# A change to a kernel

A Trainium2 kernel in raw Bass. Each change is traced through the code before it is run; then its result is given, and at the end why.

## The inputs

From the reference program:

~~~python
kernel_name = 'mk_gnn_preln_d4_gnn_r64_a3c9f1'
~~~

The reference program's inputs, by name, type and shape:

~~~text
x: float32 [100000, 16]
src: int32 [50000]
dst: int32 [50000]
edge_attr_2: float32 [50000, 2]
edge_type_8: int32 [50000]
edge_weight: float32 [50000]
L0_gnn_weight: float32 [4, 4, 16, 16]
L1_gnn_pre_w1: float32 [16, 256]
L1_gnn_pre_b1: float32 [256]
L1_gnn_pre_w2: float32 [256, 256]
L1_gnn_pre_b2: float32 [256]
L1_gnn_conv_w: float32 [256, 256]
L1_gnn_conv_b: float32 [256]
L1_gnn_post_w1: float32 [512, 256]
L1_gnn_post_b1: float32 [256]
L1_gnn_post_w2: float32 [256, 16]
L1_gnn_post_b2: float32 [16]
L2_gnn_W1: float32 [8, 16, 32]
L2_gnn_root1: float32 [16, 32]
L2_gnn_b1: float32 [32]
L2_gnn_W2: float32 [8, 32, 16]
L2_gnn_root2: float32 [32, 16]
L2_gnn_b2: float32 [16]
~~~

## The kernel

This version passes the check below. Parts that the changes do not touch are left out, as marked.

~~~python
from contextlib import ExitStack
import concourse.bass as bass
from concourse import mybir
P = 128
NODES, EDGES, F, F2, HID, RELS, BASIS, STEPS = 100000, 50000, 16, 32, 256, 8, 4, 4
NODE_PARTS = 125
NODE_COLS = NODES // NODE_PARTS
COLS = 392
SLOTS = COLS * P
GROUP, RING = 8, 7
BODY = GROUP * RING
TURNS = COLS // BODY
FULL_PARTS = EDGES // COLS
REST = EDGES - FULL_PARTS * COLS
REC = 8
LO_BITS = 9
LO, HI = 1 << LO_BITS, 256
PAD_KEY = 196 << LO_BITS
# ... lines 19 to 24 left out
fp32, fp16, bf16, i32 = mybir.dt.float32, mybir.dt.float16, mybir.dt.bfloat16, mybir.dt.int32
# ... lines 26 to 28 left out
class Chain:
    def __init__(self, eng, sem, turn=None, per_turn=0, before=0):
        self.eng, self.sem, self.n = eng, sem, before
        self.turn, self.per_turn = turn, per_turn
    def do(self, ins):
        ins.then_inc(self.sem, 1)
        self.n += 1
        return self
    def sync(self):
        base = 0 if self.turn is None else self.turn * self.per_turn
        self.eng.wait_ge(self.sem, base + self.n)
class Phase:
    spent = []
    MOST = 32
    def __init__(self, nc, name):
        self.nc, self.name, self.ctx, self.own = nc, name, ExitStack(), []
# ... lines 45 to 51 left out
    def sb(self, name, shape, dt=fp32):
        return self.ctx.enter_context(self.nc.sbuf_tensor(f"{self.name}_{name}", shape, dt))
    def ps(self, name, shape, dt=fp32):
        return self.ctx.enter_context(self.nc.psum_tensor(f"{self.name}_{name}", shape, dt))
    def sem(self, name):
        sem = self.ctx.enter_context(self.nc.semaphore(f"{self.name}_{name}"))
        self.own.append(sem.num)
        return sem
    def block(self):
        return self.ctx.enter_context(self.nc.Block())
# ... lines 62 to 66 left out
        def _(sp):
            first = 0
            for n in range(1, len(nums) + 1):
                if n == len(nums) or nums[n] != nums[n - 1] + 1:
                    sp.sem_clear(range(nums[first], nums[n - 1] + 1))
                    first = n
class PoolRing:
    def __init__(self, ctx, nc, name="all"):
        self.sems = [ctx.enter_context(nc.semaphore(f"pool_dma_{name}{g}")) for g in range(RING)]
        self.before = [0] * RING
    def done(self, eng, slot, count):
        eng.wait_ge(self.sems[slot], self.before[slot] + count)
    def end_phase(self, slots, count):
        for g in slots:
            self.before[g] += count
def node_rows(dram):
    return dram.rearrange("(p j) f -> p (j f)", p=NODE_PARTS)
def node_dma(eng, out, in_, sem):
    eng.dma_start(out[0:112], in_[0:112]).then_inc(sem, 16)
    eng.dma_start(out[112:NODE_PARTS], in_[112:NODE_PARTS]).then_inc(sem, 16)
def turns(eng, body, count=TURNS):
# ... lines 88 to 90 left out
class NormSteps:
    def __init__(self, ph, nc, s, piece, add_table, out_table):
        N = NODE_PARTS
        self.nc, self.s, self.piece = nc, s, piece
        self.src = add_table
        self.dst = node_rows(out_table)
# ... lines 97 to 102 left out
        self.landed, self.used, self.own, self.centred, self.squared, self.varied, self.rooted, self.done, self.stored, self.tick = (
            ph.sem("norm_" + n) for n in ("landed", "used", "own", "centred", "squared", "varied", "rooted", "done", "stored", "tick"))
# ... lines 105 to 108 left out
    def store(self, sp, i):
        w = self.piece * F
        sp.wait_ge(self.done, i + 1)
        node_dma(sp, self.dst[:, bass.ds(i * w, w)], self.h[:], self.stored)
    def dve(self, dve, i):
# ... lines 114 to 127 left out
        def total():
# ... lines 129 to 131 left out
            dve.sem_inc(self.tick, 1)
            nc.vector.tensor_reduce(self.mean[:], by_node(x), AX, ALU.add).then_inc(self.own, 1)
        def centre():
            dve.wait_ge(self.own, OWN * i + 2)
            wait(dve, self.done, i)
# ... lines 137 to 146 left out
        def finish():
            dve.wait_ge(self.own, OWN * i + 7)
            wait(dve, self.stored, 32 * i)
            nc.vector.scalar_tensor_tensor(out=by_node(self.h[:]), in0=by_node(self.cent[:]), scalar=0.0,
                                           in1=spread(self.inv[:]), op0=ALU.max, op1=ALU.mult).then_inc(self.done, 1)
# ... lines 152 to 161 left out
        nc = self.nc
        def square():
            act.wait_ge(self.centred, i + 1)
            wait(act, self.varied, i)
            nc.scalar.activation(self.square[:], self.cent[:], ACT.Square).then_inc(self.squared, 1)
        def root():
            act.wait_ge(self.varied, i + 1)
            nc.scalar.activation(self.root[:], self.var[:], ACT.Sqrt).then_inc(self.rooted, 1)
        return [square, root]
def wait(eng, sem, value):
    if not isinstance(value, int) or value > 0:
        eng.wait_ge(sem, value)
def setup_phase(nc, d, s):
    with Phase(nc, "su") as ph:
        keys = {n: ph.sb(n, [P, COLS], i32) for n in ("src", "dst", "typ")}
        wts = ph.sb("wts", [P, COLS])
        attr = ph.sb("attr", [P, COLS, 2])
# ... lines 179 to 193 stand in the diff
            nc.gpsimd.affine_select(out=tri[:], in_=tri[:], compare_op=ALU.is_gt, fill=0.0,
# ... lines 195 to 263 stand in the diff
            c.do(nc.vector.tensor_reduce(any_fall[:], falls[:], AX, ALU.max))
            c.sync()
            nc.vector.tensor_copy(any16[:], any_fall[:]).then_inc(found, 1)
            dve.wait_ge(counted, 1)
            c.do(nc.vector.tensor_copy(flag[:], total_ps[0:1, 0:1]))
            c.sync()
        @block.tensor
        def _(pe):
            pe.wait_ge(found, 1)
            nc.tensor.matmul(total_ps[:, 0:1], s["ones16"][:], any16[:], start=True, stop=True).then_inc(counted, 1)
def histogram_phase(nc, s, name, rec, scratch):
    with Phase(nc, name) as ph:
        ki = ph.sb("ki", [P, COLS], i32)
        digit = {"lo": ph.sb("lo", [P, COLS], i32), "hi": ph.sb("hi", [P, COLS], i32)}
        part = {n: ph.sb(n, [P, COLS], i32) for n in ("lo_a", "lo_b", "hi_a", "hi_b")}
        width = {"lo_a": 16, "lo_b": 32, "hi_a": 16, "hi_b": 16}
        hot = {n: ph.sb(n + "_hot", [P, BODY, w], fp16) for n, w in width.items()}
        zero16 = ph.sb("zero16", [P, 32], fp16)
        count_ps = {n: ph.ps(n + "_count", [16, 512]) for n in ("lo", "hi")}
        count = {"lo": ph.sb("count_lo", [16, 32]), "hi": ph.sb("count_hi", [16, 16])}
        flat = {"lo": ph.sb("flat_lo", [P, LO]), "hi": ph.sb("flat_hi", [P, HI])}
        start = ph.sb("start", [P, LO])
        start_i = ph.sb("start_i", [P, LO], i32)
        each_i = ph.sb("each_i", [P, LO], i32)
        over_i = ph.sb("over_i", [P, LO], i32)
        hot_built, hot_used, counted, flattened = ph.sem("hot_built"), ph.sem("hot_used"), ph.sem("counted"), ph.sem("flattened")
        own, taken, peown = ph.sem("own"), ph.sem("taken"), ph.sem("peown")
        split = {"lo": 32, "hi": 16}
        block = ph.block()
        @block.vector
        def _(dve):
            c = Chain(dve, own)
            c.do(nc.vector.tensor_copy(ki[:], rec[:, :, 0]))
            c.do(nc.vector.memset(zero16[:], 0.0))
            c.sync()
            c.do(nc.vector.tensor_scalar(digit["lo"][:], ki[:], LO - 1, None, ALU.bitwise_and))
# ... lines 300 to 303 left out
            c.do(nc.vector.tensor_scalar(part["lo_a"][:], digit["lo"][:], 5, None, ALU.logical_shift_right))
            c.do(nc.vector.tensor_scalar(part["lo_b"][:], digit["lo"][:], 31, None, ALU.bitwise_and))
            c.do(nc.vector.tensor_scalar(part["hi_a"][:], digit["hi"][:], 4, None, ALU.logical_shift_right))
            c.do(nc.vector.tensor_scalar(part["hi_b"][:], digit["hi"][:], 15, None, ALU.bitwise_and))
# ... lines 308 to 317 left out
            dve.wait_ge(counted, 1)
# ... lines 319 to 334 left out
        def _(pe):
# ... lines 336 to 351 left out
            last.then_inc(counted, 1)
        @block.sync
        def _(sp):
            sp.wait_ge(taken, 2)
            sp.dma_start(scratch["lo"].rearrange("(a b) -> a b", a=16), count["lo"][:]).then_inc(peown, 16)
            sp.dma_start(scratch["hi"].rearrange("(a b) -> a b", a=16), count["hi"][:]).then_inc(peown, 16)
            sp.wait_ge(peown, 32)
            sp.dma_start(flat["lo"][:], scratch["lo"].partition_broadcast(P)).then_inc(flattened, 16)
            sp.dma_start(flat["hi"][:], scratch["hi"].partition_broadcast(P)).then_inc(flattened, 16)
            sp.wait_ge(flattened, 32)
def zero_tables(sp, s, zeroed):
    n = 0
    for table in s["zero_tables"]:
        rows = node_rows(table)
        piece = 3200 if rows.shape[1] % 3200 == 0 else 3400
        for a in range(0, rows.shape[1], piece):
            node_dma(sp, rows[:, a:a + piece], s["zero"][0:NODE_PARTS, 0:piece], zeroed)
            n += 32
    for row in s["zero_rows"]:
# ... lines 371 to 376 stand in the diff
        hot = ph.sb("hot", [P, NO, buckets], fp16)
        away = ph.sb("away", [P, 2, buckets], fp16)
        seen = ph.sb("seen", [P, NO, buckets], fp16)
        junk = ph.sb("junk", [P, NJ, buckets])
        digit = ph.sb("digit", [P, COLS // SHARE])
        rank = ph.sb("rank", [P, RING, GROUP])
        rank_i = ph.sb("rank_i", [P, GROUP], i32)
        row_i = ph.sb("row_i", [P, GROUP], i32)
        col_i = ph.sb("col_i", [P, GROUP], i32)
        place = ph.sb("place", [P, RING, GROUP], i32)
        data = ph.sb("data", [P, RING, GROUP * REC])
        sums = ph.ps("sums", [P, NO, 512])
        hot_by_act, hot_by_dve, seen_added = ph.sem("hot_by_act"), ph.sem("hot_by_dve"), ph.sem("seen_added")
        summed, rank_read = ph.sem("summed"), ph.sem("rank_read")
        away_ok, made = ph.sem("away_ok"), ph.sem("made")
        placed, staged, turn_sem, own = ph.sem("placed"), ph.sem("staged"), ph.sem("turn"), ph.sem("own")
        ring = s["ring"]
# ... lines 394 to 398 left out
        block = ph.block()
        def wait_hot(eng, t, k):
            if k % SHARE == SHARE - 1:
                eng.wait_ge(hot_by_dve, t * (BODY // SHARE) + k // SHARE + 1)
            else:
                eng.wait_ge(hot_by_act, t * (BODY // SHARE * (SHARE - 1)) + k // SHARE * (SHARE - 1) + k % SHARE + 1)
        @block.vector
        def _(dve):
# ... lines 407 to 446 left out
            def index_steps(c, t, g, j, first_turn):
                def whole():
                    if not first_turn:
                        ring.done(dve, g, 16 * GROUP * t)
                    dve.wait_ge(rank_read, t * BODY + j + 1)
                    if first:
                        c.do(nc.vector.tensor_copy(rank_i[:], rank[:, g, :]))
                    else:
                        nc.vector.tensor_copy(place[:, g, :], rank[:, g, :]).then_inc(placed, 1)
# ... lines 456 to 466 left out
        def _(pe):
            def sum_columns(t, first_turn):
                for k in range(BODY):
# ... lines 470 to 474 left out
                    dst = sums[:, b, 0:buckets]
                    nc.tensor.matmul(dst, s["ones16"][:], seen[:, b, :], start=True, stop=False)
                    nc.tensor.matmul(dst, s["earlier16"][:], hot[:, b, :], start=False, stop=True).then_inc(summed, 1)
            turns(pe, sum_columns)
        @block.scalar
        def _(act):
# ... lines 481 to 484 left out
            def columns(t, first_turn):
# ... lines 486 to 494 left out
                for n, k in enumerate(mine):
# ... lines 496 to 498 left out
                    if k % GROUP == 0:
                        if not first_turn:
                            ring.done(act, g, 16 * GROUP * t)
                        nc.scalar.copy(data[:, g, :].rearrange("p (k w) -> p k w", w=REC),
                                       rec[:, bass.ds(t * BODY + g * GROUP, GROUP), :]).then_inc(staged, 1)
# ... lines 504 to 513 left out
            def _(sp):
                aside(sp)
        if norm:
            @block.sync
            def _(sp):
                norm.store(sp, 0)
                turns(sp, lambda t, first: norm.store(sp, t + 1))
                sp.wait_ge(norm.stored, 32 * (TURNS + 1))
        @block.gpsimd
        def _(pool):
            def move(t, first_turn):
                for g in range(RING):
                    pool.wait_ge(placed, RING * t + g + 1)
                    pool.sem_inc(turn_sem, 1)
                    pool.wait_ge(staged, RING * t + g + 1)
                    pool.sem_inc(turn_sem, 1)
                    for k in range(GROUP):
                        pool.indirect_dma_start(
                            out=out, out_offset=bass.IndirectOffsetOnAxis(ap=place[:, g, k:k + 1], axis=0),
                            in_=data[:, g, k * REC:(k + 1) * REC], in_offset=None).then_inc(ring.sems[g], 16)
# ... lines 534 to 537 left out
def reload_phase(nc, s, name, rec, table):
    with Phase(nc, name) as ph:
        loaded, own = ph.sem("loaded"), ph.sem("own")
        ki = ph.sb("ki", [P, COLS], i32)
        block = ph.block()
        @block.sync
        def _(sp):
            sp.dma_start(rec[:], table.rearrange("(p j) w -> p j w", j=COLS)).then_inc(loaded, 16)
        @block.vector
        def _(dve):
            dve.wait_ge(loaded, 16)
            c = Chain(dve, own)
            c.do(nc.vector.tensor_copy(ki[:], rec[:, :, 0]))
            c.sync()
            c.do(nc.vector.tensor_scalar(ki[:], ki[:], LO_BITS, None, ALU.logical_shift_right))
            c.sync()
            c.do(nc.vector.tensor_scalar(s["minus_hi"][:], ki[:], -1.0, None, ALU.mult))
            c.sync()
def enter_phase(nc):
    with Phase(nc, "enter") as ph:
        entered = ph.sem("entered")
        block = ph.block()
        @block.sync
        def _(sp):
            sp.sem_inc(entered, 1)
        @block.gpsimd
        def _(pool):
            pool.wait_ge(entered, 1)
        @block.scalar
        def _(act):
            act.wait_ge(entered, 1)
        @block.vector
        def _(dve):
            dve.wait_ge(entered, 1)
        @block.tensor
        def _(pe):
            pe.wait_ge(entered, 1)
def sort_records(nc, s, n, rec, scratch, halfway, out, aside=None, normed=None):
# ... lines 576 to 579 left out
def order_phase(nc, s, name, table, o, payload):
    with Phase(nc, name) as ph:
        rec = ph.sb("rec", [P, COLS, REC])
        before, after = ph.sb("before", [P, REC]), ph.sb("after", [P, REC])
        key = o["key"]
# ... lines 585 to 587 left out
        cleared, loaded, own, flags, turned = (ph.sem(n) for n in ("cleared", "loaded", "own", "flags", "turned"))
        block = ph.block()
        rows = table.rearrange("(p j) w -> p j w", j=COLS)
        @block.sync
        def _(sp):
            sp.dma_start(rec[:], rows).then_inc(loaded, 16)
            sp.wait_ge(cleared, 2)
            sp.dma_start(before[1:P, :], rows[0:P - 1, COLS - 1, :]).then_inc(loaded, 16)
            sp.dma_start(after[0:P - 1, :], rows[1:P, 0, :]).then_inc(loaded, 16)
        @block.vector
        def _(dve):
            nc.vector.memset(before[:], -1.0).then_inc(cleared, 1)
            nc.vector.memset(after[:], -1.0).then_inc(cleared, 1)
            dve.wait_ge(loaded, 48)
# ... lines 602 to 605 left out
            c.do(nc.vector.tensor_copy(o["other"][:], rec[:, :, 1]))
# ... lines 607 to 621 left out
            dve.sem_inc(flags, 1)
# ... lines 623 to 627 left out
        def _(pe):
            pe.wait_ge(flags, 1)
            nc.tensor.transpose(flag_ps[:, 0, :], flag[:, 0, :], s["ident"][:])
            nc.tensor.transpose(flag_ps[:, 1, :], flag[:, 1, :], s["ident"][:]).then_inc(turned, 1)
# ... lines 632 to 636 left out
        before = 0.0 if first else msgs[:, bass.ds(t * BODY - 1, 1), f]
# ... lines 638 to 640 left out
def message_phase(nc, s, name, table, fin, o, wpad, weights, fout, msgs):
# ... lines 642 to 647 left out
    with Phase(nc, name) as ph:
        idx = ph.sb("idx", [P, RING, GROUP], i32)
        rows = ph.sb("rows", [P, RING, GROUP * fin])
# ... lines 651 to 655 left out
        bank_full, scaled, summed, tick = ph.sem("bank_full"), ph.sem("scaled"), ph.sem("summed"), ph.sem("tick")
        scanned, gather = ph.sem("scanned"), o["gather"]
        ring = s["ring"]
        block = ph.block()
        @block.gpsimd
        def _(pool):
            def fetch(t, first):
                for g in range(RING):
                    pool.wait_ge(staged, RING * t + g + 1)
                    pool.sem_inc(tick, 1)
                    if not first:
                        pool.wait_ge(turned, RING * (t - 1) + g + 1)
                        pool.sem_inc(tick, 1)
                    for k in range(GROUP):
                        pool.indirect_dma_start(
                            out=rows[:, g, k * fin:(k + 1) * fin], out_offset=None, in_=table,
                            in_offset=bass.IndirectOffsetOnAxis(ap=idx[:, g, k:k + 1], axis=0)).then_inc(ring.sems[g], 16)
# ... lines 673 to 694 left out
                        last = nc.tensor.transpose(rows_ps[:, n * P:(n + 1) * P], rows[:, g, n * P:(n + 1) * P], s["ident"][:])
# ... lines 696 to 728 left out
def carry_phase(nc, s, name, o, msgs, width):
    with Phase(nc, name) as ph:
# ... lines 731 to 735 left out
        own, scanned, turned, chained, back = (ph.sem(n) for n in ("own", "scanned", "turned", "chained", "back"))
        block = ph.block()
        w = width
        @block.vector
        def _(dve):
# ... lines 741 to 745 left out
            dve.sem_inc(scanned, 1)
# ... lines 747 to 751 left out
            dve.sem_inc(chained, 1)
# ... lines 753 to 760 left out
        def _(pe):
            pe.wait_ge(scanned, 1)
            nc.tensor.transpose(last_ps[0:w, 0:P], msgs[:, COLS - 1, 0:w], s["ident"][:]).then_inc(turned, 1)
            pe.wait_ge(chained, 1)
            nc.tensor.transpose(carry_ps[:, 0:w], carry_t[0:w, :], s["ident"][0:w, 0:w]).then_inc(back, 1)
def write_phase(nc, s, name, o, msgs, width, table, beside=None):
    with Phase(nc, name) as ph:
        idx = ph.sb("idx", [P, RING, GROUP], i32)
        data = ph.sb("data", [P, RING, GROUP * width])
        staged, tick = ph.sem("staged"), ph.sem("tick")
        ring = s["ring"]
        block = ph.block()
# ... lines 773 to 775 left out
        def _(act):
            def stage(t, first):
                for g in range(RING):
                    if not first:
                        ring.done(act, g, 16 * GROUP * t)
                    col = bass.ds(t * BODY + g * GROUP, GROUP)
                    nc.scalar.copy(idx[:, g, :], o["write"][:, col]).then_inc(staged, 1)
                    nc.scalar.copy(data[:, g, :].rearrange("p (k w) -> p k w", w=width), msgs[:, col, :]).then_inc(staged, 1)
            turns(act, stage)
        @block.gpsimd
        def _(pool):
            def put(t, first):
                for g in range(RING):
                    pool.wait_ge(staged, 2 * (RING * t + g + 1))
                    pool.sem_inc(tick, 1)
                    for k in range(GROUP):
                        pool.indirect_dma_start(
                            out=table, out_offset=bass.IndirectOffsetOnAxis(ap=idx[:, g, k:k + 1], axis=0),
                            in_=data[:, g, k * width:(k + 1) * width], in_offset=None,
                            bounds_check=NODES - 1, oob_is_err=False).then_inc(ring.sems[g], 16)
# ... lines 796 to 799 left out
def norm_phase(nc, s, name, add_table, out_table):
# ... lines 801 to 803 left out
    N = NODE_PARTS
    with Phase(nc, name) as ph:
# ... lines 806 to 811 left out
        own, centred, squared, varied, rooted, done = (ph.sem(n) for n in ("own", "centred", "squared", "varied", "rooted", "done"))
        landed = [ph.sem(f"landed{b}") for b in range(2)]
        stored = [ph.sem(f"stored{b}") for b in range(2)]
        used = ph.sem("used")
        block = ph.block()
        src = None if add_table is None else node_rows(add_table)
        dst = node_rows(out_table)
# ... lines 819 to 821 left out
        def _(sp):
            for i in range(NP):
                if src is not None:
                    if i >= 2:
                        sp.wait_ge(used, i - 1)
                    node_dma(sp, add[:, i % 2, :], src[:, i * PIECE * wa:(i + 1) * PIECE * wa], landed[i % 2])
        @block.vector
        def _(dve):
# ... lines 830 to 845 left out
            def scale(i):
# ... lines 847 to 861 left out
                if i >= 2:
                    dve.wait_ge(stored[i % 2], 32 * (i // 2))
# ... lines 864 to 866 left out
                nc.vector.scalar_tensor_tensor(out=res[:, :, 0:F], in0=by_node(cent[:, i % 2, :]), scalar=0.0,
                                               in1=spread(inv[:]), op0=ALU.max, op1=ALU.mult).then_inc(done, 1)
                dve.wait_ge(done, i + 1)
# ... lines 870 to 875 left out
        def _(act):
# ... lines 877 to 880 left out
            for i in range(NP):
# ... lines 882 to 885 left out
                act.wait_ge(done, i + 1)
                node_dma(act, dst[:, i * PIECE * wh:(i + 1) * PIECE * wh], h[:, i % 2, :], stored[i % 2])
            for b in range(2):
                act.wait_ge(stored[b], 32 * ((NP + 1 - b) // 2))
def basis_phase(nc, s, attr, basis, place):
    B = BASIS
    with Phase(nc, "hat") as ph:
# ... lines 893 to 897 left out
        own, set_, far, near = ph.sem("own"), ph.sem("set"), ph.sem("far"), ph.sem("near")
        block = ph.block()
        @block.vector
        def _(dve):
            dve.wait_ge(numbered, 1)
            nc.vector.tensor_copy(place, place_i[:])
            for u in range(B):
                nc.vector.memset(shift[:, u:u + 1], 1.0 - u * 2.0 / (B - 1)).then_inc(set_, 1)
            dve.wait_ge(near, 1)
            nc.vector.tensor_tensor(basis[:].rearrange("p e (u v) -> p e u v", v=B),
                                    hat[:, 0, :, :].unsqueeze(3).to_broadcast([P, COLS, B, B]),
                                    hat[:, 1, :, :].unsqueeze(2).to_broadcast([P, COLS, B, B]), ALU.mult).then_inc(own, 1)
            dve.wait_ge(own, 1)
        @block.gpsimd
        def _(pool):
            nc.gpsimd.iota(place_i[:], pattern=[[1, COLS]], base=1, channel_multiplier=COLS).then_inc(numbered, 1)
        @block.scalar
        def _(act):
            act.wait_ge(set_, B)
            for a in range(2):
                for u in range(B):
                    nc.scalar.activation(away[:, a, :, u], attr[:, :, a], ACT.Abs, bias=shift[:, u:u + 1]).then_inc(far, 1)
            act.wait_ge(far, 2 * B)
            nc.scalar.activation(hat[:], away[:], ACT.Relu, bias=s["ones"][:, 0:1], scale=-(B - 1) / 2.0).then_inc(near, 1)
def pad_phase(nc, name, tiles, places):
    with Phase(nc, name) as ph:
        zeroed, loaded = ph.sem("zeroed"), ph.sem("loaded")
        block = ph.block()
        @block.vector
        def _(dve):
            for tile in tiles:
                nc.vector.memset(tile, 0.0).then_inc(zeroed, 1)
        @block.sync
        def _(sp):
            sp.wait_ge(zeroed, len(tiles))
            for place, source in places:
                sp.dma_start(place, source).then_inc(loaded, 16)
            if places:
                sp.wait_ge(loaded, 16 * len(places))
def split_steps(nc, x, stack):
    part = lambda a, n: stack[:, :, a * F:(a + n) * F].rearrange("p c (n f) -> p c n f", f=F)
# ... lines 939 to 944 left out
class Split:
    def __init__(self, eng, own, done):
        self.eng, self.own, self.done = eng, own, done
    def start(self, steps, count):
        self.steps, self.count, self.n = steps, count, 0
    def step(self):
        last = len(self.steps) - 1
        wait(self.eng, self.own, last * self.count + self.n)
        ins = self.steps[self.n]()
        ins.then_inc(self.own if self.n < last else self.done, 1)
# ... lines 955 to 958 left out
def split_phase(nc, name, rows, width, loads, out, copies, ones=None):
    with Phase(nc, name) as ph:
        full = ph.sb("full", [rows, width])
        parts = ph.sb("parts", [rows, 3, width], bf16)
        loaded, own, split, laid = (ph.sem(n) for n in ("loaded", "own", "split", "laid"))
        block = ph.block()
        @block.sync
        def _(sp):
            for columns, source in loads:
                sp.dma_start(full[:, columns], source).then_inc(loaded, 16)
            sp.wait_ge(split, 1)
            for n in range(copies):
                sp.dma_start(out[rows * n:rows * (n + 1), :], parts[:, n % 3, :]).then_inc(laid, 16)
            sp.wait_ge(laid, 16 * copies)
        @block.vector
        def _(dve):
            if ones is not None:
                nc.vector.memset(ones, 1.0)
            dve.wait_ge(loaded, 16 * len(loads))
# ... lines 978 to 984 left out
            dve.sem_inc(split, 1)
def fold_phase(nc, s, d, w):
    H2 = HID // P
    with Phase(nc, "fold") as ph:
# ... lines 989 to 996 left out
        loaded, turned, copied, made, own = (ph.sem(n) for n in ("loaded", "turned", "copied", "made", "own"))
        block = ph.block()
# ... lines 999 to 1003 left out
        def _(sp):
            for tile, m in mats:
                sp.dma_start(tile, m.rearrange("(h p) o -> p h o", p=P)).then_inc(loaded, 16)
            for tile, v in vecs:
                for h in range(H2):
                    sp.dma_start(tile[:, h:h + 1], v[h * P:(h + 1) * P].rearrange("(p a) -> p a", a=1)).then_inc(loaded, 16)
            sp.wait_ge(loaded, 16 * (4 + 4 * H2))
# ... lines 1011 to 1015 left out
                    last = nc.tensor.transpose(turn_ps[:, k, i * P:(i + 1) * P], pre[:, i, k * P:(k + 1) * P], s["ident"][:])
# ... lines 1017 to 1031 left out
        def _(dve):
            dve.wait_ge(turned, 1)
            nc.vector.tensor_copy(pre_t[:], turn_ps[:]).then_inc(copied, 1)
            dve.wait_ge(made, 1)
            for m, n in enumerate(("msg", "self")):
                nc.vector.tensor_copy(w[n][:], prod_ps[n][:])
                nc.vector.tensor_tensor(w[n + "_b"][:], bias_ps[:, m * H2:(m + 1) * H2], bias[n][:], ALU.add)
def node_mlp_phase(nc, s, w, add_table, table, out, tiles, idx, edge_rows):
# ... lines 1040 to 1043 left out
    with Phase(nc, "nmlp") as ph:
        norm = NormSteps(ph, nc, s, R5 * NCHUNK, add_table, table)
        rows = norm.h[:].rearrange("p (k w) -> p k w", k=R5)
# ... lines 1047 to 1056 left out
        back, back_ok, tick = ph.sem("back"), ph.sem("back_ok"), ph.sem("tick")
        split, own = ph.sem("split"), ph.sem("own")
        idx_staged = ph.sem("idx_staged")
        ring = s["ring"]
        block = ph.block()
        dst = node_rows(out)
# ... lines 1063 to 1068 left out
        def _(sp):
            norm.load(sp, 0)
            norm.load(sp, 1)
            norm.store(sp, 0)
            def move(t):
                norm.load(sp, t + 1)
                norm.store(sp, t)
            with sp.Fori(1, NT - 1) as t:
                move(t)
            norm.store(sp, NT - 1)
            sp.wait_ge(norm.stored, 32 * NT)
# ... lines 1080 to 1122 left out
                    last = nc.tensor.transpose(back_ps[0:N, g * P:(g + 1) * P], res[:, g * N:(g + 1) * N], s["ident"][:])
# ... lines 1124 to 1262 left out
        made, out, landed, turned, own = (ph.sem(n) for n in ("made", "out", "landed", "turned", "own"))
        block = ph.block()
# ... lines 1265 to 1267 left out
            c.do(nc.vector.tensor_scalar(clamped[:], o["key"][:], float(NODES - 1), None, ALU.min))
# ... lines 1269 to 1277 left out
        def _(sp):
            sp.wait_ge(made, 1)
            for a, src in enumerate((o["other"], clamped, o["write"])):
                sp.dma_start(flats[a].rearrange("(p j) -> p j", j=COLS), src[:]).then_inc(out, 16)
            sp.dma_start(same_flat.rearrange("(p j) -> p j", j=COLS), same16[:]).then_inc(out, 16)
            sp.wait_ge(out, 64)
            for a in range(3):
                sp.dma_start(back[:, a, :, :], flats[a].rearrange("(b q p) -> q b p", q=Q, p=P)).then_inc(landed, 16)
            sp.wait_ge(landed, 48)
        @block.tensor
        def _(pe):
            pe.wait_ge(landed, 48)
            for a in range(3):
                for b in range(B):
                    last = nc.tensor.transpose(turned_ps[:, a, b * Q:(b + 1) * Q], back[:, a, b, :], s["ident"][0:Q, 0:Q])
            last.then_inc(turned, 1)
def edge_mlp_phase(nc, s, w, table, tiles, same_flat, out, idx, rows):
# ... lines 1295 to 1323 left out
    with Phase(nc, "emlp") as ph:
# ... lines 1325 to 1335 left out
        staged, tick, turned, rows_ok = ph.sem("staged"), ph.sem("tick"), ph.sem("turned"), ph.sem("rows_ok")
# ... lines 1337 to 1339 left out
        own = {n: ph.sem("own_" + n) for n in "mz"}
        ring = s["ring"]
        same_in = ph.sem("same_in")
        block = ph.block()
        side = {"m": 0, "z": 1}
        @block.sync
        def _(sp):
            def load(t, first):
                for b in range(2):
                    c = 2 * t + b
                    wait(sp, scanned, PIECES * c)
                    sp.dma_start(same[:], same_flat[bass.ds(c * E, E)].partition_broadcast(P)).then_inc(same_in, 16)
            turns(sp, load)
        @block.gpsimd
        def _(pool):
            def put(c, b):
                pool.wait_ge(back_ok, c + 1)
                pool.sem_inc(tick, 1)
                for k in range(CHUNK):
                    pool.indirect_dma_start(
                        out=out, out_offset=bass.IndirectOffsetOnAxis(ap=idx_out[:, b, k:k + 1], axis=0),
                        in_=res_rows[:, b, k * F:(k + 1) * F], in_offset=None,
                        bounds_check=NODES - 1, oob_is_err=False).then_inc(ring.sems[4 + b], 16)
            def fetch(kind, c, b):
                e = side[kind]
                pool.wait_ge(staged, c + 1)
                pool.sem_inc(tick, 1)
                if not isinstance(c, int) or c >= 2:
                    pool.wait_ge(split[kind], c - 1)
                    pool.sem_inc(tick, 1)
                for k in range(CHUNK):
                    pool.indirect_dma_start(
                        out=rows[:, b, e, k * F:(k + 1) * F], out_offset=None, in_=table,
                        in_offset=bass.IndirectOffsetOnAxis(ap=idx[:, b, e, k:k + 1], axis=0)).then_inc(ring.sems[2 * b + e], 16)
# ... lines 1374 to 1506 left out
        def _(dve):
# ... lines 1508 to 1587 left out
            dve.sem_inc(staged, 1)
# ... lines 1589 to 1598 left out
def count_beside(nc, s, o, kind, inverse, ph, block):
    R = RELS
    hot = ph.sb("hot", [P, COLS, R])
    seen = ph.sb("seen", [P, COLS, R])
    after = ph.sb("after", [P, COLS])
# ... lines 1604 to 1608 left out
    own, ready, turned, chained, back = (ph.sem("count_" + n) for n in ("own", "ready", "turned", "chained", "back"))
    @block.vector
    def _(dve):
# ... lines 1612 to 1616 left out
        c.do(nc.vector.tensor_scalar(in_last[:], o["key"][:], o["key"][:, COLS - 1:COLS], None, ALU.is_equal))
# ... lines 1618 to 1624 left out
        dve.sem_inc(ready, 1)
# ... lines 1626 to 1630 left out
        dve.sem_inc(chained, 1)
# ... lines 1632 to 1644 left out
        dve.sem_inc(ready, 1)
# ... lines 1646 to 1650 left out
        dve.sem_inc(chained, 1)
# ... lines 1652 to 1665 left out
    def _(pe):
        for n in range(2):
            pe.wait_ge(ready, n + 1)
            col = COLS - 1 if n == 0 else 0
            nc.tensor.transpose(edge_ps[:, 0:P], seen[:, col, :], s["ident"][:]).then_inc(turned, 1)
            pe.wait_ge(chained, n + 1)
            nc.tensor.transpose(carry_ps[:, 0:R], carry_t[:], s["ident"][0:R, 0:R]).then_inc(back, 1)
# ... lines 1673 to 1676 left out
        block = ph.block()
        @block.vector
        def _(dve):
            nc.vector.tensor_tensor(hot[:], s["iota"][:, 0:RELS].unsqueeze(1).to_broadcast([P, COLS, RELS]),
                                    kind[:].unsqueeze(2).to_broadcast([P, COLS, RELS]), ALU.is_equal).then_inc(hot_built, 1)
            dve.wait_ge(hot_built, 1)
            nc.vector.tensor_tensor(weights[:], hot[:], inverse[:].unsqueeze(2).to_broadcast([P, COLS, RELS]), ALU.mult)
def node_relation_phase(nc, s, w, table, agg, mid_table):
# ... lines 1685 to 1687 left out
    with Phase(nc, "nrel") as ph:
        rows = ph.sb("rows", [N, R5, W1])
# ... lines 1690 to 1698 left out
        mid_turned, mid_t_ok, out_made, out_ok, tick = (ph.sem(n) for n in ("mid_turned", "mid_t_ok", "out_made", "out_ok", "tick"))
        landed = [ph.sem(f"landed{k}") for k in range(R5)]
        ring = s["ring"]
        block = ph.block()
        src, agg_rows, dst = node_rows(table), node_rows(agg), node_rows(mid_table)
# ... lines 1704 to 1715 left out
        def _(sp):
            def load(t, first):
                for k in range(R5):
                    wait(sp, mid_sum, R5 * (t - 1) + k + 1)
                    node_dma(sp, rows[:, k, :], src[:, bass.ds((t * R5 + k) * W1, W1)], landed[k])
                    node_dma(sp, sums[:, k, :], agg_rows[:, bass.ds((t * R5 + k) * W2, W2)], landed[k])
            turns(sp, load, NT)
# ... lines 1723 to 1816 left out
        def _(pool):
            def store(t, first):
                for k in range(R5):
                    pool.wait_ge(mid_ok, R5 * t + k + 1)
                    pool.sem_inc(tick, 1)
                    pool.dma_start(dst[:, bass.ds((t * R5 + k) * W2, W2)], mid[:, k, :]).then_inc(ring.sems[k], 16)
            turns(pool, store, NT)
            for k in range(R5):
                ring.done(pool, k, 16 * NT)
    s["ring"].end_phase(range(5), 16 * (NODE_COLS // NCHUNK // 5))
def propagate_phase(nc, s, name, table, gather, weight, o, msgs, next_gather=None):
    width = F if next_gather is None else F + 1
    with Phase(nc, name) as ph:
        idx = ph.sb("idx", [P, RING, GROUP], i32)
        rows = ph.sb("rows", [P, RING, GROUP * width])
        staged, used, tick, scaled, scanned = (ph.sem(n) for n in ("staged", "used", "tick", "scaled", "scanned"))
        ring = s["ring"]
        block = ph.block()
        @block.gpsimd
        def _(pool):
            def fetch(t, first):
                for g in range(RING):
                    pool.wait_ge(staged, RING * t + g + 1)
                    pool.sem_inc(tick, 1)
                    if not first:
                        pool.wait_ge(used, RING * (t - 1) + g + 1)
                        pool.sem_inc(tick, 1)
                    for k in range(GROUP):
                        pool.indirect_dma_start(
                            out=rows[:, g, k * width:(k + 1) * width], out_offset=None, in_=table,
                            in_offset=bass.IndirectOffsetOnAxis(ap=idx[:, g, k:k + 1], axis=0)).then_inc(ring.sems[g], 16)
            turns(pool, fetch)
        @block.scalar
        def _(act):
            for g in range(RING):
                nc.scalar.copy(idx[:, g, :], gather[:, g * GROUP:(g + 1) * GROUP]).then_inc(staged, 1)
            def stage(t, first):
                for g in range(RING):
                    ring.done(act, g, 16 * GROUP * (t + 1))
                    nc.scalar.copy(idx[:, g, :], gather[:, bass.ds((t + 1) * BODY + g * GROUP, GROUP)]).then_inc(staged, 1)
            turns(act, stage)
# ... lines 1858 to 1872 left out
def keep_phase(nc, name, msgs, table):
    with Phase(nc, name) as ph:
        stored = ph.sem("stored")
        block = ph.block()
        @block.sync
        def _(sp):
            sp.dma_start(table[1:1 + SLOTS, :].rearrange("(p j) f -> p j f", j=COLS), msgs[:, :, 0:F]).then_inc(stored, 16)
            sp.wait_ge(stored, 16)
def finish_phase(nc, s, table, out):
    PARTS, N = 5, NODE_PARTS
    W = NODE_COLS * F // PARTS
    with Phase(nc, "fin") as ph:
        add = ph.sb("add", [N, PARTS, W])
        summed, stored = ph.sem("summed"), ph.sem("stored")
        landed = [ph.sem(f"landed{i}") for i in range(PARTS)]
        block = ph.block()
        src, dst = node_rows(table), node_rows(out)
        @block.sync
        def _(sp):
            for i in range(PARTS):
                node_dma(sp, add[:, i, :], src[:, i * W:(i + 1) * W], landed[i])
            for i in range(PARTS):
                sp.wait_ge(summed, i + 1)
                node_dma(sp, dst[:, i * W:(i + 1) * W], add[:, i, :], stored)
            sp.wait_ge(stored, 32 * PARTS)
        @block.vector
        def _(dve):
            for i in range(PARTS):
                dve.wait_ge(landed[i], 32)
                nc.vector.tensor_tensor(add[:, i, :], s["x"][0:N, i * W:(i + 1) * W], add[:, i, :], ALU.add).then_inc(summed, 1)
def graph_kernel(nc, d, out):
    ctx = ExitStack()
    internal = lambda name, shape, dt=fp32: nc.dram_tensor(name, shape, dt, kind="Internal").ap()
    tables = {n: internal("t_" + n, (NODES, w)) for n, w in
# ... lines 1907 to 1909 left out
    scratch = {"lo": internal("count_lo", (LO,)), "hi": internal("count_hi", (HI,))}
    sorted_once, sorted_src, sorted_dst = (internal(n, (SLOTS, REC)) for n in ("sorted_once", "sorted_src", "sorted_dst"))
    flats = [internal(f"flat{a}", (SLOTS,)) for a in range(3)]
    same_flat = internal("same_flat", (SLOTS,), bf16)
    with ctx:
        def sb(name, shape, dt=fp32, to=ctx):
            return to.enter_context(nc.sbuf_tensor(name, shape, dt))
        Phase.spent.clear()
        s = dict(ring=PoolRing(ctx, nc), ident=sb("ident", [P, P]), ident16=sb("ident16", [P, P], bf16), ones=sb("ones", [P, LO]), iota=sb("iota", [P, 32]), x=sb("x_nodes", [P, NODE_COLS * F]),
                 zero_tables=[tables[n] for n in ("agg0", "agg2", "agg3", "y4")], zero_rows=[t[0:1, :] for t in steps])
        s["place"] = sb("place", [P, NODE_COLS])
        orders = []
        for n in "ba":
            orders.append(dict(
                same=sb(n + "_same", [P, COLS]),
                first=sb(n + "_first", [P, COLS]), write=sb(n + "_write", [P, COLS]),
                gather=sb(n + "_gather", [P, COLS + BODY], i32), goes_on=sb(n + "_goes_on", [P, 1]),
                cross=sb(n + "_cross", [F2, P]), span=sb(n + "_span", [F2, P])))
        by_dst, by_src = orders
        weight = sb("weight", [P, COLS])
        kind, inverse = sb("kind", [P, COLS]), sb("inverse", [P, COLS])
        by_dst.update(key=sb("b_key", [P, COLS]), other=sb("b_other", [P, COLS]))
        early = ctx.enter_context(ExitStack())
        by_src.update(key=sb("a_key", [P, COLS], fp32, early), other=sb("a_other", [P, COLS], fp32, early))
        attr = sb("attr", [P, COLS, 2], fp32, early)
        with ExitStack() as part:
            t = lambda name, shape, dt=fp32: sb(name, shape, dt, part)
# ... lines 1937 to 1949 stand in the diff
                enter_phase(nc)
                sort_records(nc, dict(s, ring=PoolRing(ctx, nc, "general")), "b", s["rec_b"], scratch, sorted_once, sorted_dst)
        order_phase(nc, s, "order_a", sorted_src, by_src, [(weight[:], 2), (attr[:], (3, 5))])
        order_phase(nc, s, "order_b", sorted_dst, by_dst, [(kind[:], 2)])
        with ExitStack() as part:
            t = lambda name, shape, dt=fp32: sb(name, shape, dt, part)
            msgs = t("msgs0", [P, COLS, F + 1])
            half = part.enter_context(ExitStack())
            basis, wpad = sb("basis", [P, COLS, BASIS * BASIS], fp32, half), sb("wpad0", [P, 8, 256], fp32, half)
            basis_phase(nc, s, attr, basis, msgs[:, :, F])
            flat_w = d["L0_gnn_weight"].rearrange("u v i o -> i (u v) o")
            pad_phase(nc, "pad0", [wpad[:]],
                      [(wpad[F * q:F * (q + 1), q, :].rearrange("p (k o) -> p k o", o=F), flat_w) for q in range(8)])
            message_phase(nc, s, "msg0", tables["h0"], F, by_src, wpad, basis, F, msgs)
            half.close()
            carry_phase(nc, s, "scan0", by_src, msgs, F)
# ... lines 1966 to 1968 left out
        with ExitStack() as part:
            t = lambda name, shape, dt=fp32: sb(name, shape, dt, part)
# ... lines 1971 to 1975 left out
            for q in range(8):
                rows = slice(F * q, F * (q + 1))
                for h in range(2):
                    places.append((w["post_w2"][:, h, q, rows], d["L1_gnn_post_w2"][h * P:(h + 1) * P, :]))
                places.append((w["post_b2"][rows, :], d["L1_gnn_post_b2"].rearrange("(p a) -> p a", a=1)))
            pad_phase(nc, "pad1", [w["post_w2"][:]], places)
            split_phase(nc, "wsplit", F, HID, [(slice(0, HID), d["L1_gnn_pre_w1"])], w["stack"], 8)
            tiles = [t(f"tile_{a}", [P, COLS + BODY], i32) for a in ("src", "dst", "write")]
            tile_order_phase(nc, s, "tiles", by_dst, flats, same_flat, tiles)
            idx, edge_rows = t("edge_idx", [P, 2, 2, CHUNK], i32), t("edge_rows", [P, 2, 2, CHUNK * F])
# ... lines 1986 to 1988 left out
        with ExitStack() as part:
            t = lambda name, shape, dt=fp32: sb(name, shape, dt, part)
# ... lines 1991 to 2052 left out
~~~

## The check

Each version is built for the chip and then run in the instruction-level simulator with its race detector on. The run must end, and the outputs must be finite and agree with the reference within bounds. A version can fail by a data race, a semaphore race, a deadlock, NaN or inf, wrong values, a read of memory that it has not written, or a refusal by the build. The simulator fills memory that was never written with NaN and refuses most reads of bytes that still belong to an earlier tile.

## Change 1, to the kernel above

~~~diff
--- before.py
+++ after.py
@@ -179,15 +179,38 @@
         iota_i = ph.sb("iota_i", [P, LO], i32)
         row_i = ph.sb("row_i", [P, 1], i32)
         tri = ph.sb("tri", [P, P])
-        filled, loaded, masked = ph.sem("filled"), ph.sem("loaded"), ph.sem("masked")
-        own, vown = ph.sem("own"), ph.sem("vown")
-        block = ph.block()
+        filled, masked = ph.sem("filled"), ph.sem("masked")
+        loaded = {n: ph.sem("loaded_" + n) for n in ("src", "dst", "typ", "wts", "attr")}
+        ring = s["ring"]
+        rest = {n: g for g, n in enumerate(("after", "src", "dst", "typ", "wts", "attr"))}
+        own, vown, tick = ph.sem("own"), ph.sem("vown"), ph.sem("tick")
+        block = ph.block()
+        full = FULL_PARTS * COLS
+        flat = {"src": (keys["src"], d["src"]), "dst": (keys["dst"], d["dst"]), "typ": (keys["typ"], d["edge_type_8"]),
+                "wts": (wts, d["edge_weight"])}
+        ea = d["edge_attr_2"]
+        def whole(eng, n):
+            tile, dram = flat[n]
+            eng.dma_start(tile[0:FULL_PARTS, :], dram[0:full].rearrange("(p j) -> p j", j=COLS)).then_inc(loaded[n], 16)
         @block.gpsimd
         def _(pool):
             nc.gpsimd.memset(s["ident"][:], 0.0).then_inc(own, 1)
             nc.gpsimd.memset(tri[:], 1.0).then_inc(own, 1)
             nc.gpsimd.iota(iota_i[:], pattern=[[1, LO]], base=0, channel_multiplier=0).then_inc(masked, 1)
             nc.gpsimd.iota(row_i[:], pattern=[[0, 1]], base=0, channel_multiplier=1).then_inc(masked, 1)
+            for m, n in enumerate(("dst", "src", "typ", "wts")):
+                tile, dram = flat[n]
+                pool.wait_ge(filled, m + 2)
+                pool.sem_inc(tick, 1)
+                if m == 0:
+                    pool.dma_start(s["after"][FULL_PARTS - 1:FULL_PARTS, :],
+                                   d["dst"][full:full + 2].rearrange("(p j) -> p j", p=1)).then_inc(ring.sems[rest["after"]], 16)
+                pool.dma_start(tile[FULL_PARTS:FULL_PARTS + 1, 0:REST],
+                               dram[full:EDGES].rearrange("(p j) -> p j", p=1)).then_inc(ring.sems[rest[n]], 16)
+            pool.wait_ge(filled, 6)
+            pool.sem_inc(tick, 1)
+            pool.dma_start(attr[FULL_PARTS:FULL_PARTS + 1, 0:REST, :],
+                           ea[full:EDGES, :].rearrange("(p j) w -> p j w", p=1)).then_inc(ring.sems[rest["attr"]], 16)
             pool.wait_ge(own, 2)
             nc.gpsimd.affine_select(out=s["ident"][:], in_=s["ident"][:], compare_op=ALU.not_equal, fill=1.0,
                                     base=0, pattern=[[-1, P]], channel_multiplier=1).then_inc(masked, 1)
@@ -195,69 +218,77 @@
                                     base=0, pattern=[[1, P]], channel_multiplier=-1).then_inc(masked, 1)
         @block.vector
         def _(dve):
+            nc.vector.memset(s["after"][:], PAD_KEY).then_inc(filled, 1)
+            nc.vector.memset(keys["dst"][:], PAD_KEY).then_inc(filled, 1)
             nc.vector.memset(keys["src"][:], PAD_KEY).then_inc(filled, 1)
-            nc.vector.memset(keys["dst"][:], PAD_KEY).then_inc(filled, 1)
             nc.vector.memset(keys["typ"][:], 0).then_inc(filled, 1)
             nc.vector.memset(wts[:], 0.0).then_inc(filled, 1)
             nc.vector.memset(attr[:], 0.0).then_inc(filled, 1)
             c = Chain(dve, vown)
-            c.do(nc.vector.memset(s["zero"][:], 0.0))
+            c.do(nc.vector.memset(s["rec_b"][:], 0.0))
             c.do(nc.vector.memset(s["rec_a"][:], 0.0))
-            c.do(nc.vector.memset(s["rec_b"][:], 0.0))
             c.do(nc.vector.memset(s["ones16"][:], 1.0))
             c.do(nc.vector.memset(s["ones"][:], 1.0))
+            c.sync()
+            dve.wait_ge(loaded["dst"], 16)
+            ring.done(dve, rest["dst"], 16)
+            nc.vector.tensor_copy(s["rec_b"][:, :, 0], keys["dst"][:])
+            nc.vector.tensor_scalar(s["rec_a"][:, :, 1], keys["dst"][:], float(NODES - 1), None, ALU.min)
+            dve.wait_ge(loaded["src"], 16)
+            ring.done(dve, rest["src"], 16)
+            nc.vector.tensor_copy(s["rec_a"][:, :, 0], keys["src"][:])
+            nc.vector.tensor_scalar(s["rec_b"][:, :, 1], keys["src"][:], float(NODES - 1), None, ALU.min)
+            dve.wait_ge(loaded["typ"], 16)
+            ring.done(dve, rest["typ"], 16)
+            nc.vector.tensor_copy(s["rec_b"][:, :, 2], keys["typ"][:])
+            dve.wait_ge(loaded["wts"], 16)
+            ring.done(dve, rest["wts"], 16)
+            nc.vector.tensor_copy(s["rec_a"][:, :, 2], wts[:])
+            dve.wait_ge(loaded["attr"], 16)
+            ring.done(dve, rest["attr"], 16)
+            nc.vector.tensor_copy(s["rec_a"][:, :, 3:5], attr[:])
             dve.wait_ge(masked, 4)
             nc.vector.tensor_copy(s["row"][:], row_i[:])
             nc.vector.tensor_copy(s["ident16"][:], s["ident"][:])
             nc.vector.tensor_copy(s["iota"][:], iota_i[:, 0:32])
             nc.vector.tensor_copy(s["iota16"][:], iota_i[:])
             nc.vector.tensor_copy(s["earlier16"][:], tri[:])
-            dve.wait_ge(loaded, 16 * 12)
-            c.sync()
-            for rec, key, other in (("rec_a", "src", "dst"), ("rec_b", "dst", "src")):
-                nc.vector.tensor_copy(s[rec][:, :, 0], keys[key][:])
-                nc.vector.tensor_scalar(s[rec][:, :, 1], keys[other][:], float(NODES - 1), None, ALU.min)
-            nc.vector.tensor_copy(s["rec_a"][:, :, 2], wts[:])
-            nc.vector.tensor_copy(s["rec_a"][:, :, 3:5], attr[:])
-            nc.vector.tensor_copy(s["rec_b"][:, :, 2], keys["typ"][:])
+            nc.vector.memset(s["zero"][:], 0.0)
+            ring.done(dve, rest["after"], 16)
+        @block.scalar
+        def _(act):
+            act.wait_ge(filled, 6)
+            whole(act, "wts")
+            act.dma_start(attr[0:FULL_PARTS, :, :], ea[0:full, :].rearrange("(p j) w -> p j w", j=COLS)).then_inc(loaded["attr"], 16)
         @block.sync
         def _(sp):
-            sp.wait_ge(filled, 5)
-            full = FULL_PARTS * COLS
-            for tile, dram in ((keys["src"], d["src"]), (keys["dst"], d["dst"]), (keys["typ"], d["edge_type_8"]),
-                               (wts, d["edge_weight"])):
-                sp.dma_start(tile[0:FULL_PARTS, :], dram[0:full].rearrange("(p j) -> p j", j=COLS)).then_inc(loaded, 16)
-                sp.dma_start(tile[FULL_PARTS:FULL_PARTS + 1, 0:REST],
-                             dram[full:EDGES].rearrange("(p j) -> p j", p=1)).then_inc(loaded, 16)
-            ea = d["edge_attr_2"]
-            sp.dma_start(attr[0:FULL_PARTS, :, :], ea[0:full, :].rearrange("(p j) w -> p j w", j=COLS)).then_inc(loaded, 16)
-            sp.dma_start(attr[FULL_PARTS:FULL_PARTS + 1, 0:REST, :],
-                         ea[full:EDGES, :].rearrange("(p j) w -> p j w", p=1)).then_inc(loaded, 16)
-            x_rows = node_rows(d["x"])
-            node_dma(sp, s["x"][0:NODE_PARTS, :], x_rows, loaded)
-            sp.wait_ge(loaded, 16 * 12)
+            sp.wait_ge(filled, 1)
+            sp.dma_start(s["after"][0:FULL_PARTS - 1, :],
+                         d["dst"][COLS:full].rearrange("(p j) -> p j", j=COLS)[:, 0:2]).then_inc(s["after_in"], 16)
+            for m, n in enumerate(("dst", "src", "typ")):
+                sp.wait_ge(filled, m + 2)
+                whole(sp, n)
+            node_dma(sp, s["x"][0:NODE_PARTS, :], node_rows(d["x"]), s["x_in"])
+    s["ring"].end_phase(range(6), 16)
 def descent_phase(nc, s, flag, sorted_dst):
     with Phase(nc, "desc") as ph:
-        after = ph.sb("after", [P, REC])
         falls = ph.sb("falls", [P, COLS])
         any_fall = ph.sb("any_fall", [P, 1])
         any16 = ph.sb("any16", [P, 1], fp16)
+        after = ph.sb("after", [P, 1])
         total_ps = ph.ps("total_ps", [P, 8])
-        padded, loaded, stored, own, found, counted = (ph.sem(n) for n in ("padded", "loaded", "stored", "own", "found", "counted"))
+        own, found, counted = (ph.sem(n) for n in ("own", "found", "counted"))
         block = ph.block()
         key = s["rec_b"][:, :, 0]
         @block.sync
         def _(sp):
-            rows = sorted_dst.rearrange("(p j) w -> p j w", j=COLS)
-            sp.dma_start(rows, s["rec_b"][:]).then_inc(stored, 16)
-            sp.wait_ge(stored, 16)
-            sp.wait_ge(padded, 1)
-            sp.dma_start(after[0:P - 1, :], rows[1:P, 0, :]).then_inc(loaded, 16)
+            sp.dma_start(sorted_dst.rearrange("(p j) w -> p j w", j=COLS), s["rec_b"][:]).then_inc(s["dst_out"], 16)
         @block.vector
         def _(dve):
-            nc.vector.memset(after[:], PAD_KEY).then_inc(padded, 1)
-            dve.wait_ge(loaded, 16)
             c = Chain(dve, own)
+            dve.wait_ge(s["after_in"], 16)
+            c.do(nc.vector.tensor_copy(after[:], s["after"][:, 0:1]))
+            c.sync()
             c.do(nc.vector.tensor_tensor(falls[:, 0:COLS - 1], key[:, 0:COLS - 1], key[:, 1:COLS], ALU.is_gt))
             c.do(nc.vector.tensor_tensor(falls[:, COLS - 1:COLS], key[:, COLS - 1:COLS], after[:, 0:1], ALU.is_gt))
             c.sync()
@@ -371,6 +402,8 @@
         sp.dma_start(row, s["zero"][0:1, 0:row.shape[1]]).then_inc(zeroed, 16)
         n += 16
     sp.wait_ge(zeroed, n)
+    sp.wait_ge(s["dst_out"], 16)
+    sp.wait_ge(s["x_in"], 32)
 def sort_pass(nc, s, name, rec, minus_digit, base, buckets, out, first, aside=None, normed=None):
     NO, SHARE, NJ = 8, 4, 4
     with Phase(nc, name) as ph:
@@ -1937,13 +1970,15 @@
             s.update(zero=t("zero", [P, 3400]), iota16=t("iota16", [P, LO], fp16), earlier16=t("earlier16", [P, P], fp16), ones16=t("ones16", [P, P], fp16),
                      rec_a=t("rec_a", [P, COLS, REC]), rec_b=t("rec_b", [P, COLS, REC]), minus_lo=t("minus_lo", [P, COLS]),
                      minus_hi=t("minus_hi", [P, COLS]), row=t("row", [P, 1]),
-                     base_lo=t("base_lo", [P, LO], fp16), base_hi=t("base_hi", [P, HI], fp16))
+                     base_lo=t("base_lo", [P, LO], fp16), base_hi=t("base_hi", [P, HI], fp16), after=t("after", [P, 2], i32),
+                     x_in=part.enter_context(nc.semaphore("x_in")), dst_out=part.enter_context(nc.semaphore("dst_out")),
+                     after_in=part.enter_context(nc.semaphore("after_in")))
             setup_phase(nc, d, s)
             flag = t("flag", [1, 1], i32)
             descent_phase(nc, s, flag, sorted_dst)
             zeroed = part.enter_context(nc.semaphore("zeroed"))
             sort_records(nc, s, "a", s["rec_a"], scratch, sorted_once, sorted_src, lambda sp: zero_tables(sp, s, zeroed), tables["h0"])
-            Phase.spent.append(zeroed.num)
+            Phase.spent += [zeroed.num, s["x_in"].num, s["dst_out"].num, s["after_in"].num]
             recycle(nc)
             unsorted = nc.values_load(flag[0:1, 0:1])
             with nc.If(unsorted != 0):
~~~

### Trace

1. The hunks, in the diff's order.
- Hunk 1: `loaded` becomes one semaphore per input. `rest` maps after, src, dst, typ, wts, attr to ring slots 0 to 5. Pool issues six one-partition tail DMAs on `ring.sems`, each behind `filled`. New semaphore `tick`.
- Hunk 2, DVE: new memset of `s["after"]`, so `filled` reaches 6. The record copies wait per input. The `s["zero"]` memset moves to the end, without an increment.
- Hunk 2, ACT and SP: ACT loads `wts` and `attr`. SP loads `s["after"][0:126]` on `after_in`, then dst, src, typ, then `x` on `x_in`. `end_phase(range(6), 16)` is added.
- Hunk 2, `descent_phase`: the store signals `dst_out` with no wait in the phase. Local `after` is now [P, 1], copied from `s["after"]`.
- Hunk 3: `zero_tables` waits on `dst_out` and `x_in`.
- Hunk 4: allocates `after` [P, 2] i32 and three semaphores, later added to `Phase.spent`.

2. Constants. FULL_PARTS = 50000 // 392 = 127, full = 49784, REST = 216. The SP source `dst[392:49784]` has 49392 = 126 × 392 elements, so 126 rows of 2, matching `s["after"][0:126, :]`. Row p holds dst[392(p+1)], the first key of partition p+1. Pool writes row 126 from `dst[49784:49786]`, the first key of partition 127. Row 127 keeps PAD_KEY = 100352. These are the values the old reload gave. All these DMAs are i32 to i32, so no cast, and the last dimension is a contiguous pair.

3. `filled`. One engine increments it, in the order after (1), dst (2), src (3), typ (4), wts (5), attr (6). SP waits 1 for `after`, then 2, 3, 4 for dst, src, typ. Pool waits 2, 3, 4, 5 for dst, src, typ, wts, with the `after` row under the wait for 2, and then 6 for attr. ACT waits 6 for both loads. Each DMA follows the memset of its own tile, and the whole and tail writes cover disjoint partitions (0..126 against 127; for `after`, 0..125 against 126).

4. Load semaphores. Each `loaded[n]` and each ring slot 0 to 5 takes exactly one DMA, so a wait for 16 has one meaning. `before` is all 0 at this point, so `ring.done(dve, rest["dst"], 16)` waits `sems[2] >= 16`. Every record copy stands behind both the whole and the tail wait of its source. `c.sync()` waits `vown >= 4`, which orders the memsets of `rec_b` and `rec_a` before the column writes, and those writes touch distinct columns. The memsets of the source tiles reach DVE through the DMA that waited on `filled`. No wait is circular: DVE raises `filled` to 6 before its first wait, and Pool's waits need only that and `own`.

5. Ring bookkeeping. `end_phase(range(6), 16)` sets `before` to 16 for slots 0 to 5 and leaves slot 6 at 0, equal to the real values. In the first sort pass, `ring.done(dve, g, 16 * GROUP * t)` at t = 1 waits 144 on slot 0 and 128 on slot 6; at t = 6 it waits 784 and 768. All six tail DMAs were waited on by DVE inside setup, the last by `ring.done(dve, rest["after"], 16)`, so no early increment can fill a later count.

6. `masked` still gets 4 increments from Pool, and `dve.wait_ge(masked, 4)` precedes the copies of `row_i`, `ident`, `iota_i` and `tri`. The `s["zero"]` memset is now unchained, but its readers are in `zero_tables`, several phases later. It relies on the phase end, as do the neighbouring copies such as `s["earlier16"]`. The `Phase` exit code is left out.

7. The descent read of `s["after"]`. `dve.wait_ge(s["after_in"], 16)` covers rows 0..125, step 5 covers row 126, and step 3 covers row 127. The copy converts i32 to fp32, exact below 2^24, and `c.sync()` orders it before `is_gt` reads `after[:, 0:1]`. All 128 rows are written before the read.

8. The load of `x`. The removed lines `dve.wait_ge(loaded, 16 * 12)` and `sp.wait_ge(loaded, 16 * 12)` covered ten edge DMAs and the two `node_dma` parts. The only printed wait on `x_in` is now `sp.wait_ge(s["x_in"], 32)` at the end of `zero_tables`. The two DMAs stay in flight past setup, writing `s["x"]`, a tile of the outer context. Question: does anything read `s["x"]` before that wait completes?

9. The call is `sort_records(nc, s, "a", ..., lambda sp: zero_tables(sp, s, zeroed), tables["h0"])`, so `aside` is `zero_tables` and `normed` is `tables["h0"]`. A norm that fills h0 must read `s["x"]`. In `sort_pass`, one `@block.sync` body runs `aside(sp)` and another, under `if norm:`, runs `norm.store`. If one pass received both, the DVE norm steps would read `x` with only SP waiting on `x_in`, which is a race: the Trainium skill, in "DMA: Bandwidth & Descriptors", states that only the full semaphore count shows the data has landed. The body of `sort_records` (lines 576 to 579) is left out. What is printed is two separate SP bodies, each under its own condition, and a `first` flag for a two-pass sort. That fits `aside` in one pass and `normed` in the other, and the printed lines do not show which comes first.

10. The store to `sorted_dst`. It reads `s["rec_b"]` and stays in flight until `sp.wait_ge(s["dst_out"], 16)`. Writers of `rec_b` or `sorted_dst` after descent belong to sort "b", under `nc.If`, after `zero_tables`. Descent only reads `rec_b`. Sort "a" uses `rec_a`, `sorted_once` and `sorted_src`. `order_phase` reads `sorted_dst` later still. The `rec_b` writes before the store cross the same phase boundary as before, and the store remains the first SP instruction there.

11. Clears. `x_in`, `dst_out` and `after_in` enter `Phase.spent` only after sort "a", when each has been waited to its full count (32, 16, 16), so no clear meets a pending increment. Setup now owns filled, masked, five loaded, own, vown, tick = 10 semaphores instead of 5; descent drops from 6 to 3. How `MOST = 32` triggers `recycle` is left out; every DMA semaphore that setup owns is waited to 16 inside the phase. The new tile `after` holds 8 bytes per partition.

12. Weighing. No printed line gives a certain fault: counts, shapes, values and ring offsets agree. The riskiest new access is the deferred load into `s["x"]`, closed by `sp.wait_ge(s["x_in"], 32)` together with the phase end, provided the norm runs in a pass after `aside`. The residual risk is a data race on `x` if that order differs, then a semaphore complaint on the reused ring. The forecast is a pass.

Verdict before the run: it passes the check (chance of passing: 72 in 100).

### Result

The version passed the check. It also gave the right result on a Trainium2 chip.

## Why change 1 passed

A near version failed with a data race:

~~~text
RaceCondition: Single-core race (core 0)
READ(ident) without proper synchronization with prior op WRITE(ident) which is Pool instruction #5, but this READ is only synchronized with Pool instructions through #4.
Prior Instruction I-52 :  PL Memset out=[dt.float32@ident_set:[[128, 128], [1, 128]]] mode=Const constant=0  update:S[su_own]++1
Current Instruction I-73 :  PL TensorScalarAffineSelect out=[dt.float32@ident_set:[[128, 128], [1, 128]]] in=[R[Pool_val_1065353216_74], dt.float32@ident_set:[[128, 128], [1, 128]]] base=0 pattern=[[-1, 128]] channel_multiplier=1 compare_op=AluOpType.not_equal fill_value=nan  update:S[su_masked]++1
~~~

From that version to this one (the hunks that bear on the fault; 3 others are left out):

~~~diff
--- before.py
+++ after.py
@@ -182,6 +182,7 @@
         filled, masked = ph.sem("filled"), ph.sem("masked")
         loaded = {n: ph.sem("loaded_" + n) for n in ("src", "dst", "typ", "wts", "attr")}
-        rest = {n: ph.sem("rest_" + n) for n in ("after", "src", "dst", "typ", "wts", "attr")}
-        own, vown = ph.sem("own"), ph.sem("vown")
+        ring = s["ring"]
+        rest = {n: g for g, n in enumerate(("after", "src", "dst", "typ", "wts", "attr"))}
+        own, vown, tick = ph.sem("own"), ph.sem("vown"), ph.sem("tick")
         block = ph.block()
         full = FULL_PARTS * COLS
@@ -201,14 +202,14 @@
                 tile, dram = flat[n]
                 pool.wait_ge(filled, m + 2)
-                pool.sem_inc(own, 1)
+                pool.sem_inc(tick, 1)
                 if m == 0:
                     pool.dma_start(s["after"][FULL_PARTS - 1:FULL_PARTS, :],
-                                   d["dst"][full:full + 2].rearrange("(p j) -> p j", p=1)).then_inc(rest["after"], 16)
+                                   d["dst"][full:full + 2].rearrange("(p j) -> p j", p=1)).then_inc(ring.sems[rest["after"]], 16)
                 pool.dma_start(tile[FULL_PARTS:FULL_PARTS + 1, 0:REST],
-                               dram[full:EDGES].rearrange("(p j) -> p j", p=1)).then_inc(rest[n], 16)
+                               dram[full:EDGES].rearrange("(p j) -> p j", p=1)).then_inc(ring.sems[rest[n]], 16)
             pool.wait_ge(filled, 6)
-            pool.sem_inc(own, 1)
+            pool.sem_inc(tick, 1)
             pool.dma_start(attr[FULL_PARTS:FULL_PARTS + 1, 0:REST, :],
-                           ea[full:EDGES, :].rearrange("(p j) w -> p j w", p=1)).then_inc(rest["attr"], 16)
+                           ea[full:EDGES, :].rearrange("(p j) w -> p j w", p=1)).then_inc(ring.sems[rest["attr"]], 16)
             pool.wait_ge(own, 2)
             nc.gpsimd.affine_select(out=s["ident"][:], in_=s["ident"][:], compare_op=ALU.not_equal, fill=1.0,
~~~

The weakest place is `pool.wait_ge(own, 2)` before the first `affine_select`, which reads `s["ident"]` after Pool's own memset. The wait proves that both memsets finished only if they alone can raise `own` to 2. The change puts five `sem_inc` calls in front of that wait, four in the loop and one before the `attr` tail DMA. Here they are `pool.sem_inc(tick, 1)`, so `own` keeps exactly two increments, both attached to the memsets of `ident` and `tri`.

The near version had `pool.sem_inc(own, 1)` there, so `own` totals 7 and can reach 2 with neither memset complete. Its message names that pair: READ(ident) by I-73, the `affine_select`, is not synchronized with I-52, the memset carrying `S[su_own]++1`. In the original kernel the same wait was safe because no other line of `setup_phase` incremented `own`.

The rule comes from the Trainium skill. "PSUM — Partial Sum Buffer" states that an increment on a sequencer-only instruction does not signal completion of earlier engine work; its example is a nop, and it lists semaphore operations in the same class. "GPSIMD Engine Reference" states that consecutive Pool instructions are no barrier between cores, though it warns of reads across cores' partitions; harm on the chip from the near version is not run. The move of the tail DMAs to `ring.sems` is not tied to the message.

The trace in hindsight. The trace missed the place where the near version broke: step 1 lists `tick` without its purpose, and step 4 mentions `own` only for circular waits, never counting its two increments against `pool.wait_ge(own, 2)`. Steps 2 to 5 and 7 carried the forecast; their counts and those of step 11 hold on recount (49392 = 126 × 392; waits 144, 128, 784, 768; 10 and 3 semaphores). Steps 6, 9, 10 and 11 rested on left-out lines: the `Phase` exit, `sort_records`, `recycle`. The run settles step 9's doubt, since the race detector reported no early read of `s["x"]`, and also the doubts on the unchained `s["zero"]` memset and the reused ring.

To carry over. When a change inserts `sem_inc` calls on an engine ahead of an existing `wait_ge`, count every increment of the waited semaphore and confirm that the waited value cannot be reached before the producers are complete.
